# A change to a kernel

A Trainium2 kernel in raw Bass. Each change is traced through the code before it is run; then its result is given, and at the end why.

## The inputs

From the reference program:

~~~python
kernel_name = 'mk_lm_tower_d2_tok_ids1024_r4_ac0129'
~~~

The reference program's inputs, by name, type and shape:

~~~text
x: int32 [16, 256]
L0_tok_emb_table: float32 [64, 179]
L0_tok_proj_w: float32 [77, 2112]
L0_tok_proj_b: float32 [77]
L0_tok_window: float32 [64]
L0_attn_Wq: float32 [256, 256]
L0_attn_bq: float32 [256]
L0_attn_Wk: float32 [256, 256]
L0_attn_bk: float32 [256]
L0_attn_Wv: float32 [256, 256]
L0_attn_bv: float32 [256]
L0_ffn_weight: float32 [256, 256]
L1_attn_Wq: float32 [16, 16, 256]
L1_attn_bq: float32 [16, 16]
L1_attn_Wk: float32 [16, 16, 256]
L1_attn_bk: float32 [16, 16]
L1_attn_Wv: float32 [16, 16, 256]
L1_attn_bv: float32 [16, 16]
L1_ffn_w_freq_real: float32 [256, 256]
L1_ffn_w_freq_imag: float32 [256, 256]
L1_ffn_bias: float32 [256]
~~~

## The kernel

This version passes the check below. Parts that the changes do not touch are left out, as marked.

~~~python
from contextlib import ExitStack
import numpy as np
import concourse.bass as bass
from concourse import mybir
F32 = mybir.dt.float32
BF16 = mybir.dt.bfloat16
I32 = mybir.dt.int32
ALU = mybir.AluOpType
ACT = mybir.ActivationFunctionType
AX = mybir.AxisListType
P = 128
NB, L, D = 16, 256, 256
NT = L // P
NK = D // P
H, HD = 16, 16
HALF = H // 2
J = 4
G = H // J
VW = HD + 1
SLOT = 32
ONE = HD
Q_PARTS = (0, 1, 2, 0, 1, 0)
K_PARTS = (0, 0, 0, 1, 1, 2)
STACK = len(Q_PARTS) * HD
SHIFT = 2
FULL = STACK + SHIFT
M = 128
V, NFFT = 64, 64
NFR = L // NFFT + 1
NFQ = NFFT // 2 + 1
PAIRS = NB * NFR // 2
DE = 179
DS = D - DE
EPS = 1e-5
ITERS = 6
U, NU = 2, 4
EW = P + HD
NEG = -1e30
def build(nc, t):
    ctx = ExitStack()
    with ctx:
        def sb(name, shape, dt=F32, where=None):
            return (where or ctx).enter_context(nc.sbuf_tensor(name, shape, dt))
        def sem(name):
            return ctx.enter_context(nc.semaphore(name))
        def scratch(name, shape, dt=F32):
            return nc.dram_tensor(name, shape, dt, kind="Internal").ap()
        k2_dram = scratch("k2_scratch", [NB, P, H * M])
        tok_parts = [scratch(f"tok_parts{n}", [NB, 2, 3, H * HD, L], BF16) for n in range(2)]
# ... lines 50 to 54 left out
        half = sb("half", [P, 4])
        passed = sb("passed", [P, 4])
# ... lines 57 to 61 left out
        bv = [sb(f"bv{n}", [P, D]) for n in range(2)]
        wt = sb("wt", [P, NK, D])
        wf = sb("wf", [P, NK, D])
        bf = sb("bf", [P, D])
        mask = sb("mask", [P, 2, 2 * P], BF16)
        identb = sb("identb", [P, P], BF16)
# ... lines 68 to 72 left out
        yT = sb("yT", [P, NK, L])
        ps = ctx.enter_context(nc.psum_tensor("ps", [P, 8, 512], F32))
        def bank(n, k=1):
            return ps[:, n, :] if k == 1 else ps[:, n:n + k, :]
# ... lines 77 to 84 left out
        with ExitStack() as tmp:
# ... lines 86 to 119 left out
            FPB = PAIRS // 8
            NTILE = NB * NT
            with nc.Block() as block:
                @block.sync
                def _(sp):
                    for dst, src in ((ids_fr[:], t["ids_fr"]), (iota_r[:], t["iota"].partition_broadcast(NFFT)),
                                     (iota_c[:], t["iota_c"]), (dft[:], t["dft"]), (window[:], t["window"])):
                        sp.dma_start(dst, src).then_inc(in_ids, 16)
                    for dst, src in ((wp[:], t["wp"]), (emb[:], t["emb"]), (interp[:], t["interp"]),
                                     (proj[PAIRS:PAIRS + 1, 0, :], t["proj_b"]), (proj[PAIRS:PAIRS + 1, 1, :], t["zero"])):
                        sp.dma_start(dst, src).then_inc(in_tok, 16)
                    for dst, src in ((ident[:], t["ident"]), (half[:], t["half"]),
                                     (mask32[:], t["mask"])):
                        sp.dma_start(dst, src).then_inc(in_rest, 16)
                    sp.wait_ge(in_rest, 16 * (3 + 6 * 2 + 1))
                @block.gpsimd
                def _(pool):
                    pool.wait_ge(habs_ready, 1)
                    pool.partition_all_reduce(hsum[:], habs[:], P, bass.bass_isa.ReduceOp.add).then_inc(hsum_ready, 1)
# ... lines 139 to 258 left out
        qstk = sb("qstk", [P, H, L], BF16)
        kstk = sb("kstk", [P, H, L], BF16)
        xT = sb("xT", [P, G, L])
        xden = sb("xden", [P, NT, H])
        xo = sb("xo", [P, NT, D])
        def ln_statistics(dve, b, q, chain, ready):
            for i in range(NT):
                dve.bn_stats(stats[:, i, :], h[:, b * NT + i, :]).then_inc(chain, 1)
            dve.wait_ge(chain, q * NT + NT)
            dve.tensor_copy(passed[:], half[:])
            for i in range(NT):
                dve.bn_aggr(mv[:, i, :], stats[:, i, :]).then_inc(ready, 1)
        def ln_rstd(pool, q, statistics, chain, ready):
            pool.wait_ge(statistics, q * NT + NT)
            pool.tensor_tensor(rstd[:], mv[:, :, 1], half[:, 2:4], ALU.add).then_inc(chain, 1)
            pool.wait_ge(chain, q + 1)
            pool.tensor_tensor(rstd[:], rstd[:], half[:, 0:2], ALU.pow).then_inc(ready, 1)
        def ln_scale(dve, b, q, rstd_ready, ready):
            dve.wait_ge(rstd_ready, q + 1)
            for i in range(NT):
                dve.tensor_scalar(y[:, i, :], h[:, b * NT + i, :], mv[:, i, 0:1], rstd[:, i:i + 1],
                                  ALU.subtract, ALU.mult).then_inc(ready, 1)
# ... lines 281 to 286 left out
        def project(pe, n, vbank, ready):
            for out, w in ((1, wq[n]), (2, wk[n])):
                for a in range(2):
                    for k in range(NK):
                        last = pe.matmul(bank(out)[:, a * L:(a + 1) * L], w[:, k, a * P:(a + 1) * P], yT[:, k, :],
                                         start=k == 0, stop=k == NK - 1)
            last.then_inc(ready, 1)
            for i in range(NT):
                for k in range(NK):
                    last = pe.matmul(bank(vbank)[:, i * D:(i + 1) * D], yT[:, k, i * P:(i + 1) * P], wv[n][:, k, :],
                                     start=k == 0, stop=k == NK - 1)
            last.then_inc(ready, 1)
# ... lines 299 to 304 left out
        def split_qk(dve, q, q32, parts, rest, ready, chain, done):
            dve.wait_ge(ready, q * 4 + 4)
            dve.tensor_tensor(rest[:], q32[:], parts[:, :, 0], ALU.subtract)
            dve.tensor_tensor(parts[:, :, 1], q32[:], parts[:, :, 0], ALU.subtract).then_inc(chain, 1)
            dve.wait_ge(chain, q + 1)
            dve.tensor_tensor(parts[:, :, 2], rest[:], parts[:, :, 1], ALU.subtract).then_inc(done, 1)
        def store_parts(sp, dram, tile, stored):
            sp.dma_start(dram.rearrange("a x (c p) l -> p (a x c) l", p=P), tile.rearrange("p a x c l -> p (a x c) l"))\
              .then_inc(stored, 16)
        def load_stack(sp, dram, stack, which, loaded):
            for n, part in enumerate(which):
                sp.dma_start(stack[n * HD:(n + 1) * HD], dram[part].rearrange("(h d) l -> d h l", d=HD)).then_inc(loaded, 16)
        def heads_to_tokens(pe, first, ready):
            for i in range(NT):
                for g in range(G):
                    last = pe.transpose(bank(first + i)[:, g * P:(g + 1) * P], xT[:, g, i * P:(i + 1) * P], ident[:])
            last.then_inc(ready, 1)
        def attention_out(dve, b, first, xo_ps, chain, done):
            dve.wait_ge(xo_ps, b + 1)
            out = bank(first, 2).rearrange("p t (h s) -> p t h s", s=SLOT)
            dve.reciprocal(xden[:], out[:, :, :, ONE]).then_inc(chain, 1)
            dve.wait_ge(chain, b * 2 + 1)
            dve.tensor_tensor(xo[:].rearrange("p t (h d) -> p t h d", d=HD), out[:, :, :, 0:HD],
                              xden[:].unsqueeze(3).to_broadcast([P, NT, H, HD]), ALU.mult).then_inc(chain, 1)
            dve.wait_ge(chain, b * 2 + 2)
            rows = bass.ds(b * NT, NT)
            dve.tensor_tensor(h[:, rows, :], h[:, rows, :], xo[:], ALU.add).then_inc(done, 1)
        def heads(ap, width=HD):
            return ap.rearrange("p (h w) -> p h w", w=width)
# ... lines 334 to 341 left out
            nmax = sb("nmax", [P, H], F32, tmp)
# ... lines 343 to 359 left out
            def pipeline(eng, step):
                for b in range(-3, 1):
                    step(b)
                with eng.Fori(1, NB - 3) as b:
                    step(b)
                for b in range(NB - 3, NB + 1):
                    step(b)
            def has(c):
                return not isinstance(c, int) or 0 <= c < NB
            with nc.Block() as block:
                @block.sync
                def _(sp):
                    sp.sem_inc(k2_stored, 16)
                    sp.sem_inc(parts_stored, 16)
                    sp.sem_inc(lm_stored, 16)
                    def step(b):
                        if has(b + 1):
                            c = b + 1
                            sp.wait_ge(parts_done, c + 1)
                            store_parts(sp, tok_parts[0][c], parts[:], parts_stored)
                            sp.wait_ge(lmparts_done, c + 1)
                            store_parts(sp, lm_parts[c], lmparts[:], lm_stored)
                            if has(b):
                                sp.wait_ge(s_ps, c)
                            sp.wait_ge(lm_stored, c * 16 + 32)
                            for a, which in ((0, Q_PARTS), (1, K_PARTS)):
                                load_stack(sp, lm_parts[c, a], lmstk[:, a], which, lm_loaded)
                        if has(b):
                            sp.wait_ge(k2_done, b + 1)
                            sp.dma_start(k2_dram[b], k2[:].rearrange("p h m -> p (h m)")).then_inc(k2_stored, 16)
                    pipeline(sp, step)
                    sp.wait_ge(k2_stored, 16 * NB + 16)
                    sp.wait_ge(parts_stored, 16 * NB + 16)
# ... lines 393 to 409 left out
                    def step(b):
                        if has(b + 3):
                            ln_rstd(pool, b + 3, ln_stat, pow_step, ln_rstd_done)
                        if has(b + 1):
                            landmarks(b + 1)
                        if has(b):
                            pool.wait_ge(rinv_done, b + 1)
                            pool.wait_ge(k2_stored, b * 16 + 16)
                            pool.tensor_tensor(k2[:], expo[:], rinv[:].unsqueeze(2).to_broadcast([P, H, M]),
                                               ALU.mult).then_inc(k2_done, 1)
# ... lines 420 to 520 left out
        with ExitStack() as tmp:
            va = sb("va", [P, NT, H, VW], F32, tmp)
# ... lines 523 to 525 left out
            nparts = sb("nparts", [P, SHIFT, 3, H], BF16, tmp)
# ... lines 527 to 547 left out
            LAST = ITERS - 1
            NSTK = 16 * (4 * len(Q_PARTS) + 1)
# ... lines 550 to 557 left out
            def batches(eng, ahead_first, both):
                ahead_first()
                with eng.Fori(0, NB // 2 - 1) as pair:
                    both(pair * 2, 0, True)
                    both(pair * 2 + 1, 1, True)
                both(NB - 2, 0, True)
                both(NB - 1, 1, False)
            with nc.Block() as block:
                @block.sync
                def _(sp):
                    def load(b, x):
                        load_stack(sp, tok_parts[0][b, 0], qstk, Q_PARTS, stk_loaded)
                        load_stack(sp, tok_parts[0][b, 1], kstk, K_PARTS, stk_loaded)
                        load_stack(sp, lm_parts[b, 0], qlstk, Q_PARTS, stk_loaded)
                        load_stack(sp, lm_parts[b, 1], klstk, K_PARTS, stk_loaded)
                        sp.dma_start(va[:].rearrange("p t h w -> p (t h w)"), vall[:, b, :]).then_inc(stk_loaded, 16)
# ... lines 574 to 717 left out
                def _(pe):
                    def logits(b, g):
                        if g > 0:
                            pe.wait_ge(nmax_done, b * G + g)
                        for j in range(J):
                            head = g * J + j
                            pe.matmul(bank(j)[:, 0:L], qlstk[0:STACK, head, :], kstk[0:STACK, head, :], start=True, stop=True)
                            for i in range(NT):
                                last = pe.matmul(bank(j)[:, L + i * P:L + (i + 1) * P],
                                                 qstk[0:STACK, head, i * P:(i + 1) * P], klstk[0:STACK, head, :],
                                                 start=True, stop=True)
                        last.then_inc(s_ps, 1)
# ... lines 730 to 761 left out
                    def first():
                        pe.wait_ge(clear, 2)
                        pe.wait_ge(stk_loaded, NSTK)
                        for g in range(G):
                            logits(0, g)
# ... lines 767 to 772 left out
                    def both(b, x, more):
                        for half_ in range(2):
# ... lines 775 to 783 left out
                            for k in range(ITERS):
# ... lines 785 to 793 left out
                                if more and half_ == 0 and k < G:
                                    if k == 0:
                                        pe.wait_ge(stk_loaded, (b + 2) * NSTK)
                                    logits(b + 1, k)
                                if more and half_ == 0 and k == G:
# ... lines 799 to 825 left out
                        last.then_inc(x_ps, 1)
                        pe.wait_ge(xT_done, b + 1)
                        heads_to_tokens(pe, 2, xo_ps)
                        pe.wait_ge(h_done, b + 1)
                    batches(pe, first, both)
        with ExitStack() as tmp:
# ... lines 832 to 835 left out
            va = [sb(f"va1{x}", [P, NT, H, SLOT], F32, tmp) for x in range(2)]
            nmax = sb("nmax1", [P, NT, H], F32, tmp)
# ... lines 838 to 840 left out
            pT = sb("pT", [P, 2, J, W3], F32, tmp)
            res = sb("res", [P, NT, D], F32, tmp)
# ... lines 843 to 852 left out
            def batches(eng, first_half, second_half):
                first_half(None, 0, 0, 0)
                with eng.Fori(0, NB // 2 - 1) as pair:
                    for x in range(2):
                        b = pair * 2 + x
                        first_half(b, b + 1, 1 - x, b * 3 + 2)
                        second_half(b, x, b * 3 + 4)
                first_half(NB - 2, NB - 1, 1, NB * 3 - 4)
                second_half(NB - 2, 0, NB * 3 - 2)
                first_half(NB - 1, None, 0, 0)
                second_half(NB - 1, 1, NB * 3 - 1)
            with nc.Block() as block:
                @block.sync
                def _(sp):
                    sp.sem_inc(stored, 16)
                    sp.sem_inc(parts_stored, 16)
                    def load(c):
                        sp.wait_ge(parts_done, c + 1)
                        store_parts(sp, tok_parts[1][c], parts[:], parts_stored)
                        if not isinstance(c, int) or c > 0:
                            sp.wait_ge(st_ps, c * G)
                        sp.wait_ge(parts_stored, c * 16 + 32)
                        load_stack(sp, tok_parts[1][c, 0], qstk, Q_PARTS, stk_loaded)
                        load_stack(sp, tok_parts[1][c, 1], kstk, K_PARTS, stk_loaded)
                    def first_half(b, c, x, n):
                        if b is not None:
                            sp.wait_ge(nrow_done, b + 1)
                            sp.dma_start(shift1[b].rearrange("x c h l -> (x c h) l"), nrow[:]).then_inc(nrow_stored, 16)
                            sp.wait_ge(nrow_stored, b * 16 + 16)
                            for i in range(NT):
                                sp.dma_start(qstk[STACK:FULL, :, i * P:(i + 1) * P], shift1[b, :, i]).then_inc(shift_loaded, 16)
                        if c is not None:
                            load(c)
                    def second_half(b, x, n):
                        sp.wait_ge(res_done, b + 1)
                        sp.dma_start(t["out"][b].rearrange("(t p) d -> p t d", p=P), res[:]).then_inc(stored, 16)
                    batches(sp, first_half, second_half)
                    sp.wait_ge(stored, 16 * NB + 16)
                @block.gpsimd
                def _(pool):
                    def first_half(b, c, x, n):
                        if c is not None:
                            for i in range(2):
                                ln_rstd(pool, n + i, ln_stat, pow_step, ln_rstd_done)
                    def second_half(b, x, n):
                        ln_rstd(pool, n, ln_stat, pow_step, ln_rstd_done)
                    batches(pool, first_half, second_half)
                @block.scalar
                def _(act):
                    def copy_yT(n):
                        act.wait_ge(yT_ps, n + 1)
                        act.activation(yT[:].rearrange("p k m -> p (k m)"), bank(0), ACT.Copy).then_inc(yT_done, 1)
                    def exponentials(b, g):
                        act.wait_ge(st_ps, b * G + g + 1)
                        act.activation(pT[:, g % 2], bank(4, 4)[:, :, 0:W3], ACT.Exp, scale=0.25).then_inc(exp_done, 1)
                    def copy_out(b, g):
                        act.wait_ge(pv_ps, b * G + g + 1)
                        act.activation(xT[:, g, :], bank(3)[:, 0:L], ACT.Copy).then_inc(xT_done, 1)
                    def first_half(b, c, x, n):
                        if c is not None:
                            copy_yT(n)
                            copy_yT(n + 1)
                        if b is not None:
                            act.wait_ge(nrow_ps, b + 1)
                            act.activation(nrow[:], bank(4)[0:SHIFT * NT * H, 0:P // 2].bitcast(BF16), ACT.Copy).then_inc(nrow_done, 1)
                        if c is not None:
                            act.wait_ge(qkv_ps, c * 2 + 1)
                            act.wait_ge(parts_stored, c * 16 + 16)
                            copy_qk(act, 1, q32, parts, qk_done)
                    def second_half(b, x, n):
                        exponentials(b, 0)
                        for g in range(G):
                            if g + 1 < G:
                                exponentials(b, g + 1)
                            copy_out(b, g)
                        copy_yT(n)
                    batches(act, first_half, second_half)
                @block.vector
                def _(dve):
                    for x in range(2):
                        dve.memset(va[x][:], 0.0).then_inc(clear, 1)
                        dve.wait_ge(clear, x + 1)
                        dve.memset(va[x][:, :, :, ONE:ONE + 1], 1.0)
                    dve.memset(kstk[STACK:P], 1.0)
                    dve.memset(npad[:], 0.0).then_inc(clear, 1)
                    def maxima(b, g):
                        if b is None:
                            return
                        dve.wait_ge(s_ps, b * G + g + 1)
                        cols = nmax[:, :, g * J:(g + 1) * J]
                        dve.tensor_reduce(cols[:, 0, :], bank(4, 4)[:, :, 0:P], axis=AX.X, op=ALU.max, negate=True)
                        dve.tensor_reduce(cols[:, 1, :], bank(4, 4)[:, :, P:W3], axis=AX.X, op=ALU.max,
                                          negate=True).then_inc(nmax_done, 1)
                    def first_half(b, c, x, n):
                        if c is not None:
                            ln_statistics(dve, c, n, ln_step, ln_stat)
                        maxima(b, 0)
                        if c is not None:
                            ln_scale(dve, c, n, ln_rstd_done, y_done)
                        maxima(b, 1)
                        if c is not None:
                            rows = bass.ds(c * NT, NT)
                            dve.wait_ge(ffn_ps, c + 1)
                            dve.tensor_tensor(h[:, rows, :], h[:, rows, :], bank(1).rearrange("p (t d) -> p t d", t=NT),
                                              ALU.add).then_inc(ffn_done, 1)
                            dve.wait_ge(ffn_done, c + 1)
                            dve.tensor_copy(passed[:], half[:])
                            ln_statistics(dve, c, n + 1, ln_step, ln_stat)
                        maxima(b, 2)
                        if c is not None:
                            ln_scale(dve, c, n + 1, ln_rstd_done, y_done)
                        maxima(b, 3)
                        if b is not None:
                            dve.wait_ge(nmax_done, b * G + G)
                            dve.tensor_copy(nparts[:, 0], nmax[:]).then_inc(npart_step, 1)
                            dve.wait_ge(npart_step, b + 1)
                            dve.tensor_tensor(nparts[:, 1], nmax[:], nparts[:, 0], ALU.subtract).then_inc(nparts_done, 1)
                        if c is not None:
                            split_qk(dve, c, q32, parts, rest, qk_done, split_step, parts_done)
                            dve.wait_ge(qkv_ps, c * 2 + 2)
                            for i in range(NT):
                                dve.tensor_tensor(va[x][:, i, :, 0:HD], heads(bank(0)[:, i * D:(i + 1) * D]), heads(bv[1][:]),
                                                  ALU.add).then_inc(v_done, 1)
                    def second_half(b, x, n):
                        rows = bass.ds(b * NT, NT)
                        attention_out(dve, b, 4, xo_ps, out_step, h_done)
                        dve.wait_ge(h_done, b + 1)
                        dve.tensor_copy(passed[:], half[:])
                        ln_statistics(dve, b, n, ln_step, ln_stat)
                        ln_scale(dve, b, n, ln_rstd_done, y_done)
                        dve.wait_ge(stored, b * 16 + 16)
                        dve.tensor_tensor(res[:], h[:, rows, :], bf[:].unsqueeze(1).to_broadcast([P, NT, D]),
                                          ALU.add).then_inc(bias_done, 1)
                        dve.wait_ge(bias_done, b + 1)
                        dve.wait_ge(four_ps, b + 1)
                        dve.tensor_tensor(res[:], res[:], bank(1).rearrange("p (t d) -> p t d", t=NT),
                                          ALU.add).then_inc(res_done, 1)
                    batches(dve, first_half, second_half)
                @block.tensor
                def _(pe):
                    pe.wait_ge(clear, 3)
                    def features(n):
                        pe.wait_ge(y_done, (n + 1) * NT)
                        transpose_y(pe, yT_ps)
                        pe.wait_ge(yT_done, n + 1)
                    def ffn(w, ready):
                        for i in range(NT):
                            for k in range(NK):
                                last = pe.matmul(bank(1)[:, i * D:(i + 1) * D], yT[:, k, i * P:(i + 1) * P], w[:, k, :],
                                                 start=k == 0, stop=k == NK - 1)
                        last.then_inc(ready, 1)
                    def logits(b, g, transposed):
                        left, right = (kstk, qstk) if transposed else (qstk, kstk)
                        rows = slice(0, FULL if transposed else STACK)
                        if transposed:
                            if g == 0:
                                pe.wait_ge(shift_loaded, (b + 1) * (16 * NT))
                                pe.wait_ge(nrow_done, b + 1)
                            else:
                                pe.wait_ge(exp_done, b * G + g)
                        elif g == 0:
                            pe.wait_ge(stk_loaded, (b + 1) * NSTK1)
                        else:
                            pe.wait_ge(nmax_done, b * G + g)
                        for j in range(J):
                            pe.matmul(bank(4 + j)[:, 0:2 * P], identb[:], mask[:, int(transposed), :], start=True, stop=False)
                            for c, (q, k) in enumerate(((0, 0), (1, 1), (1, 0))):
                                l, r = (k, q) if transposed else (q, k)
                                last = pe.matmul(bank(4 + j)[:, c * P:(c + 1) * P], left[rows, g * J + j, l * P:(l + 1) * P],
                                                 right[rows, g * J + j, r * P:(r + 1) * P], start=False, stop=c == 2)
                        last.then_inc(st_ps if transposed else s_ps, 1)
                    def weighted_values(b, g, x):
                        pe.wait_ge(exp_done, b * G + g + 1)
                        if g > 0:
                            pe.wait_ge(xT_done, b * G + g)
                        for j in range(J):
                            out = bank(3)[SLOT * j:SLOT * (j + 1), :]
                            v = [va[x][:, i, g * J + j, :] for i in range(NT)]
                            pe.matmul(out[:, 0:P], v[0], pT[:, g % 2, j, 0:P], start=True, stop=True)
                            pe.matmul(out[:, P:L], v[0], pT[:, g % 2, j, 2 * P:W3], start=True, stop=False)
                            last = pe.matmul(out[:, P:L], v[1], pT[:, g % 2, j, P:2 * P], start=False, stop=True)
                        last.then_inc(pv_ps, 1)
                    def first_half(b, c, x, n):
                        if b is not None:
                            logits(b, 0, False)
                        if c is not None:
                            features(n)
                        if b is not None:
                            logits(b, 1, False)
                        if c is not None:
                            ffn(wt, ffn_ps)
                        if b is not None:
                            logits(b, 2, False)
                        if c is not None:
                            features(n + 1)
                        if b is not None:
                            logits(b, 3, False)
                            pe.wait_ge(nparts_done, b + 1)
                            pe.transpose(bank(4)[:, 0:P // 2].bitcast(BF16), npad[:], identb[:]).then_inc(nrow_ps, 1)
                        if c is not None:
                            project(pe, 1, 0, qkv_ps)
                    def second_half(b, x, n):
                        logits(b, 0, True)
                        for g in range(G):
                            if g + 1 < G:
                                logits(b, g + 1, True)
                            weighted_values(b, g, x)
                        pe.wait_ge(xT_done, b * G + G)
                        heads_to_tokens(pe, 4, xo_ps)
                        features(n)
                        ffn(wf, four_ps)
                    batches(pe, first_half, second_half)
def host_arrays(inputs):
# ... lines 1066 to 1097 left out
    out["half"] = np.tile(np.array([-0.5, -0.5, EPS, EPS], f), (P, 1))
# ... lines 1099 to 1117 left out
def kernel(**inputs):
# ... lines 1119 to 1122 left out
    t = {name: nc.dram_tensor(f"in_{name}", a.shape, mybir.dt.from_np(a.dtype), kind="ExternalInput").ap()
         for name, a in arrays.items()}
    t["out"] = nc.dram_tensor("out", (NB, L, D), F32, kind="ExternalOutput").ap()
# ... lines 1126 to 1129 left out
~~~

## The check

Each version is built for the chip and then run in the instruction-level simulator with its race detector on. The run must end, and the outputs must be finite and agree with the reference within bounds. A version can fail by a data race, a semaphore race, a deadlock, NaN or inf, wrong values, a read of memory that it has not written, or a refusal by the build. The simulator fills memory that was never written with NaN and refuses most reads of bytes that still belong to an earlier tile.

## Change 1, to the kernel above

~~~diff
--- before.py
+++ after.py
@@ -833,12 +833,13 @@
             parts = sb("partsb", [P, 2, 3, 2, L], BF16, tmp)
             rest = sb("restb", [P, 2, 2, L], F32, tmp)
             W3 = 3 * P
+            PR = H // 2
             va = [sb(f"va1{x}", [P, NT, H, SLOT], F32, tmp) for x in range(2)]
-            nmax = sb("nmax1", [P, NT, H], F32, tmp)
+            nmax = sb("nmax1", [P, 3, H], F32, tmp)
             npad = sb("npad", [P, P], BF16, tmp)
             nparts = npad[:, 0:SHIFT * NT * H].rearrange("p (x c h) -> p x c h", x=SHIFT, c=NT)
             nrow = sb("nrow1", [SHIFT * NT * H, P], BF16, tmp)
-            pT = sb("pT", [P, 2, J, W3], F32, tmp)
+            pT = sb("pT", [P, 2, 2, W3], F32, tmp)
             res = sb("res", [P, NT, D], F32, tmp)
             names = ("ln_stat", "ln_rstd_done", "y_done", "ln_step", "pow_step", "yT_ps", "yT_done", "ffn_ps",
                      "ffn_done", "qkv_ps", "qk_done", "v_done", "split_step", "parts_done", "parts_stored",
@@ -850,83 +851,98 @@
              nrow_ps, nrow_done, nrow_stored, shift_loaded, st_ps, exp_done, pv_ps, xT_done, xo_ps, out_step,
              h_done, clear, four_ps, bias_done, res_done, stored) = (sem("tl_" + n) for n in names)
             NSTK1 = 16 * 2 * len(Q_PARTS)
-            def batches(eng, first_half, second_half):
-                first_half(None, 0, 0, 0)
+            def pipeline(eng, step):
+                step(-1, 1)
+                step(0, 0)
                 with eng.Fori(0, NB // 2 - 1) as pair:
-                    for x in range(2):
-                        b = pair * 2 + x
-                        first_half(b, b + 1, 1 - x, b * 3 + 2)
-                        second_half(b, x, b * 3 + 4)
-                first_half(NB - 2, NB - 1, 1, NB * 3 - 4)
-                second_half(NB - 2, 0, NB * 3 - 2)
-                first_half(NB - 1, None, 0, 0)
-                second_half(NB - 1, 1, NB * 3 - 1)
+                    step(pair * 2 + 1, 1)
+                    step(pair * 2 + 2, 0)
+                step(NB - 1, 1)
+                step(NB, 0)
+            def has(c):
+                return not isinstance(c, int) or 0 <= c < NB
+            def layernorms(b):
+                if isinstance(b, int) and b <= 0:
+                    return None, 2 * b + 2, 2 * b + 3
+                n = 3 * b + 1 if not isinstance(b, int) or b < NB else 3 * NB - 1
+                return n, n + 1, n + 2
+            def pair_banks(u):
+                return bank(4 + 2 * (u % 2), 2)
             with nc.Block() as block:
                 @block.sync
                 def _(sp):
                     sp.sem_inc(stored, 16)
                     sp.sem_inc(parts_stored, 16)
-                    def load(c):
-                        sp.wait_ge(parts_done, c + 1)
-                        store_parts(sp, tok_parts[1][c], parts[:], parts_stored)
-                        if not isinstance(c, int) or c > 0:
-                            sp.wait_ge(st_ps, c * G)
-                        sp.wait_ge(parts_stored, c * 16 + 32)
-                        load_stack(sp, tok_parts[1][c, 0], qstk, Q_PARTS, stk_loaded)
-                        load_stack(sp, tok_parts[1][c, 1], kstk, K_PARTS, stk_loaded)
-                    def first_half(b, c, x, n):
-                        if b is not None:
+                    def step(b, x):
+                        if has(b):
                             sp.wait_ge(nrow_done, b + 1)
                             sp.dma_start(shift1[b].rearrange("x c h l -> (x c h) l"), nrow[:]).then_inc(nrow_stored, 16)
                             sp.wait_ge(nrow_stored, b * 16 + 16)
                             for i in range(NT):
                                 sp.dma_start(qstk[STACK:FULL, :, i * P:(i + 1) * P], shift1[b, :, i]).then_inc(shift_loaded, 16)
-                        if c is not None:
-                            load(c)
-                    def second_half(b, x, n):
-                        sp.wait_ge(res_done, b + 1)
-                        sp.dma_start(t["out"][b].rearrange("(t p) d -> p t d", p=P), res[:]).then_inc(stored, 16)
-                    batches(sp, first_half, second_half)
+                        if has(b - 1):
+                            sp.wait_ge(res_done, b)
+                            sp.dma_start(t["out"][b - 1].rearrange("(t p) d -> p t d", p=P), res[:]).then_inc(stored, 16)
+                        if has(b + 1):
+                            sp.wait_ge(parts_done, b + 2)
+                            store_parts(sp, tok_parts[1][b + 1], parts[:], parts_stored)
+                            if has(b):
+                                sp.wait_ge(st_ps, b * PR + PR)
+                            sp.wait_ge(parts_stored, (b + 1) * 16 + 32)
+                            load_stack(sp, tok_parts[1][b + 1, 0], qstk, Q_PARTS, stk_loaded)
+                            load_stack(sp, tok_parts[1][b + 1, 1], kstk, K_PARTS, stk_loaded)
+                    pipeline(sp, step)
                     sp.wait_ge(stored, 16 * NB + 16)
                 @block.gpsimd
                 def _(pool):
-                    def first_half(b, c, x, n):
-                        if c is not None:
-                            for i in range(2):
-                                ln_rstd(pool, n + i, ln_stat, pow_step, ln_rstd_done)
-                    def second_half(b, x, n):
-                        ln_rstd(pool, n, ln_stat, pow_step, ln_rstd_done)
-                    batches(pool, first_half, second_half)
+                    def step(b, x):
+                        four, tern, attn = layernorms(b)
+                        if has(b - 1):
+                            ln_rstd(pool, four, ln_stat, pow_step, ln_rstd_done)
+                        if has(b + 1):
+                            ln_rstd(pool, tern, ln_stat, pow_step, ln_rstd_done)
+                            ln_rstd(pool, attn, ln_stat, pow_step, ln_rstd_done)
+                    pipeline(pool, step)
                 @block.scalar
                 def _(act):
                     def copy_yT(n):
                         act.wait_ge(yT_ps, n + 1)
                         act.activation(yT[:].rearrange("p k m -> p (k m)"), bank(0), ACT.Copy).then_inc(yT_done, 1)
-                    def exponentials(b, g):
-                        act.wait_ge(st_ps, b * G + g + 1)
-                        act.activation(pT[:, g % 2], bank(4, 4)[:, :, 0:W3], ACT.Exp, scale=0.25).then_inc(exp_done, 1)
+                    def exponentials(b, u):
+                        if has(b):
+                            act.wait_ge(st_ps, b * PR + u + 1)
+                            act.activation(pT[:, u % 2], pair_banks(u)[:, :, 0:W3], ACT.Exp, scale=0.25).then_inc(exp_done, 1)
                     def copy_out(b, g):
-                        act.wait_ge(pv_ps, b * G + g + 1)
-                        act.activation(xT[:, g, :], bank(3)[:, 0:L], ACT.Copy).then_inc(xT_done, 1)
-                    def first_half(b, c, x, n):
-                        if c is not None:
-                            copy_yT(n)
-                            copy_yT(n + 1)
-                        if b is not None:
+                        if has(b):
+                            act.wait_ge(pv_ps, b * PR + 2 * g + 2)
+                            act.activation(xT[:, g, :], bank(3)[:, 0:L], ACT.Copy).then_inc(xT_done, 1)
+                    def step(b, x):
+                        four, tern, attn = layernorms(b)
+                        if has(b - 1):
+                            copy_yT(four)
+                        if has(b):
                             act.wait_ge(nrow_ps, b + 1)
                             act.activation(nrow[:], bank(4)[0:SHIFT * NT * H, 0:P // 2].bitcast(BF16), ACT.Copy).then_inc(nrow_done, 1)
-                        if c is not None:
-                            act.wait_ge(qkv_ps, c * 2 + 1)
-                            act.wait_ge(parts_stored, c * 16 + 16)
+                        if has(b + 1):
+                            copy_yT(tern)
+                        for u in range(3):
+                            exponentials(b, u)
+                        copy_out(b, 0)
+                        exponentials(b, 3)
+                        if has(b + 1):
+                            copy_yT(attn)
+                        exponentials(b, 4)
+                        if has(b + 1):
+                            act.wait_ge(qkv_ps, (b + 1) * 2 + 1)
+                            act.wait_ge(parts_stored, (b + 1) * 16 + 16)
                             copy_qk(act, 1, q32, parts, qk_done)
-                    def second_half(b, x, n):
-                        exponentials(b, 0)
-                        for g in range(G):
-                            if g + 1 < G:
-                                exponentials(b, g + 1)
-                            copy_out(b, g)
-                        copy_yT(n)
-                    batches(act, first_half, second_half)
+                        copy_out(b, 1)
+                        exponentials(b, 5)
+                        exponentials(b, 6)
+                        copy_out(b, 2)
+                        exponentials(b, 7)
+                        copy_out(b, 3)
+                    pipeline(act, step)
                 @block.vector
                 def _(dve):
                     for x in range(2):
@@ -935,133 +951,154 @@
                         dve.memset(va[x][:, :, :, ONE:ONE + 1], 1.0)
                     dve.memset(kstk[STACK:P], 1.0)
                     dve.memset(npad[:], 0.0).then_inc(clear, 1)
-                    def maxima(b, g):
-                        if b is None:
-                            return
-                        dve.wait_ge(s_ps, b * G + g + 1)
-                        cols = nmax[:, :, g * J:(g + 1) * J]
-                        dve.tensor_reduce(cols[:, 0, :], bank(4, 4)[:, :, 0:P], axis=AX.X, op=ALU.max, negate=True)
-                        dve.tensor_reduce(cols[:, 1, :], bank(4, 4)[:, :, P:W3], axis=AX.X, op=ALU.max,
-                                          negate=True).then_inc(nmax_done, 1)
-                    def first_half(b, c, x, n):
-                        if c is not None:
-                            ln_statistics(dve, c, n, ln_step, ln_stat)
-                        maxima(b, 0)
-                        if c is not None:
-                            ln_scale(dve, c, n, ln_rstd_done, y_done)
-                        maxima(b, 1)
-                        if c is not None:
-                            rows = bass.ds(c * NT, NT)
-                            dve.wait_ge(ffn_ps, c + 1)
-                            dve.tensor_tensor(h[:, rows, :], h[:, rows, :], bank(1).rearrange("p (t d) -> p t d", t=NT),
+                    def maxima(b, *pairs):
+                        if has(b):
+                            for u in pairs:
+                                dve.wait_ge(s_ps, b * PR + u + 1)
+                                dve.tensor_reduce(nmax[:, :, 2 * u:2 * u + 2].rearrange("p c j -> p j c"),
+                                                  pair_banks(u)[:, :, 0:W3].rearrange("p j (c n) -> p j c n", c=3),
+                                                  axis=AX.X, op=ALU.max, negate=True).then_inc(nmax_done, 1)
+                    def step(b, x):
+                        four, tern, attn = layernorms(b)
+                        if has(b - 1):
+                            attention_out(dve, b - 1, 1, xo_ps, out_step, h_done)
+                        maxima(b, 0, 1)
+                        if has(b - 1):
+                            dve.wait_ge(h_done, b)
+                            dve.tensor_copy(passed[:], half[:])
+                            ln_statistics(dve, b - 1, four, ln_step, ln_stat)
+                        maxima(b, 2, 3)
+                        if has(b - 1):
+                            ln_scale(dve, b - 1, four, ln_rstd_done, y_done)
+                        maxima(b, 4, 5)
+                        if has(b + 1):
+                            ln_statistics(dve, b + 1, tern, ln_step, ln_stat)
+                        maxima(b, 6, 7)
+                        if has(b):
+                            dve.wait_ge(nmax_done, b * PR + PR)
+                            dve.tensor_tensor(nmax[:, 1], nmax[:, 1], nmax[:, 2], ALU.min).then_inc(npart_step, 1)
+                            dve.wait_ge(npart_step, b * 2 + 1)
+                            dve.tensor_copy(nparts[:, 0], nmax[:, 0:2]).then_inc(npart_step, 1)
+                            dve.wait_ge(npart_step, b * 2 + 2)
+                            dve.tensor_tensor(nparts[:, 1], nmax[:, 0:2], nparts[:, 0], ALU.subtract).then_inc(nparts_done, 1)
+                        if has(b + 1):
+                            if has(b - 1):
+                                dve.wait_ge(yT_ps, four + 1)
+                            ln_scale(dve, b + 1, tern, ln_rstd_done, y_done)
+                        if has(b - 1):
+                            dve.wait_ge(stored, b * 16)
+                            dve.tensor_tensor(res[:], h[:, bass.ds((b - 1) * NT, NT), :],
+                                              bf[:].unsqueeze(1).to_broadcast([P, NT, D]), ALU.add).then_inc(bias_done, 1)
+                            dve.wait_ge(bias_done, b)
+                            dve.wait_ge(four_ps, b)
+                            dve.tensor_tensor(res[:], res[:], bank(1).rearrange("p (t d) -> p t d", t=NT),
+                                              ALU.add).then_inc(res_done, 1)
+                        if has(b + 1):
+                            rows = bass.ds((b + 1) * NT, NT)
+                            dve.wait_ge(ffn_ps, b + 2)
+                            dve.tensor_tensor(h[:, rows, :], h[:, rows, :], bank(2).rearrange("p (t d) -> p t d", t=NT),
                                               ALU.add).then_inc(ffn_done, 1)
-                            dve.wait_ge(ffn_done, c + 1)
+                            dve.wait_ge(ffn_done, b + 2)
                             dve.tensor_copy(passed[:], half[:])
-                            ln_statistics(dve, c, n + 1, ln_step, ln_stat)
-                        maxima(b, 2)
-                        if c is not None:
-                            ln_scale(dve, c, n + 1, ln_rstd_done, y_done)
-                        maxima(b, 3)
-                        if b is not None:
-                            dve.wait_ge(nmax_done, b * G + G)
-                            dve.tensor_copy(nparts[:, 0], nmax[:]).then_inc(npart_step, 1)
-                            dve.wait_ge(npart_step, b + 1)
-                            dve.tensor_tensor(nparts[:, 1], nmax[:], nparts[:, 0], ALU.subtract).then_inc(nparts_done, 1)
-                        if c is not None:
-                            split_qk(dve, c, q32, parts, rest, qk_done, split_step, parts_done)
-                            dve.wait_ge(qkv_ps, c * 2 + 2)
+                            ln_statistics(dve, b + 1, attn, ln_step, ln_stat)
+                            ln_scale(dve, b + 1, attn, ln_rstd_done, y_done)
+                            split_qk(dve, b + 1, q32, parts, rest, qk_done, split_step, parts_done)
+                            dve.wait_ge(qkv_ps, (b + 1) * 2 + 2)
                             for i in range(NT):
-                                dve.tensor_tensor(va[x][:, i, :, 0:HD], heads(bank(0)[:, i * D:(i + 1) * D]), heads(bv[1][:]),
-                                                  ALU.add).then_inc(v_done, 1)
-                    def second_half(b, x, n):
-                        rows = bass.ds(b * NT, NT)
-                        attention_out(dve, b, 4, xo_ps, out_step, h_done)
-                        dve.wait_ge(h_done, b + 1)
-                        dve.tensor_copy(passed[:], half[:])
-                        ln_statistics(dve, b, n, ln_step, ln_stat)
-                        ln_scale(dve, b, n, ln_rstd_done, y_done)
-                        dve.wait_ge(stored, b * 16 + 16)
-                        dve.tensor_tensor(res[:], h[:, rows, :], bf[:].unsqueeze(1).to_broadcast([P, NT, D]),
-                                          ALU.add).then_inc(bias_done, 1)
-                        dve.wait_ge(bias_done, b + 1)
-                        dve.wait_ge(four_ps, b + 1)
-                        dve.tensor_tensor(res[:], res[:], bank(1).rearrange("p (t d) -> p t d", t=NT),
-                                          ALU.add).then_inc(res_done, 1)
-                    batches(dve, first_half, second_half)
+                                dve.tensor_tensor(va[1 - x][:, i, :, 0:HD], heads(bank(0)[:, i * D:(i + 1) * D]),
+                                                  heads(bv[1][:]), ALU.add).then_inc(v_done, 1)
+                    pipeline(dve, step)
                 @block.tensor
                 def _(pe):
                     pe.wait_ge(clear, 3)
                     def features(n):
                         pe.wait_ge(y_done, (n + 1) * NT)
                         transpose_y(pe, yT_ps)
+                    def ffn(n, out, w, ready):
                         pe.wait_ge(yT_done, n + 1)
-                    def ffn(w, ready):
                         for i in range(NT):
                             for k in range(NK):
-                                last = pe.matmul(bank(1)[:, i * D:(i + 1) * D], yT[:, k, i * P:(i + 1) * P], w[:, k, :],
+                                last = pe.matmul(bank(out)[:, i * D:(i + 1) * D], yT[:, k, i * P:(i + 1) * P], w[:, k, :],
                                                  start=k == 0, stop=k == NK - 1)
                         last.then_inc(ready, 1)
-                    def logits(b, g, transposed):
+                    def block_logits(u, transposed, ready):
                         left, right = (kstk, qstk) if transposed else (qstk, kstk)
                         rows = slice(0, FULL if transposed else STACK)
-                        if transposed:
-                            if g == 0:
+                        for j in range(2):
+                            out = pair_banks(u)[:, j, :]
+                            pe.matmul(out[:, 0:2 * P], identb[:], mask[:, int(transposed), :], start=True, stop=False)
+                            for c, (q, k) in enumerate(((0, 0), (1, 1), (1, 0))):
+                                l, r = (k, q) if transposed else (q, k)
+                                last = pe.matmul(out[:, c * P:(c + 1) * P], left[rows, 2 * u + j, l * P:(l + 1) * P],
+                                                 right[rows, 2 * u + j, r * P:(r + 1) * P], start=False, stop=c == 2)
+                        last.then_inc(ready, 1)
+                    def logits(b, *pairs):
+                        if has(b):
+                            for u in pairs:
+                                if u == 0:
+                                    pe.wait_ge(stk_loaded, (b + 1) * NSTK1)
+                                if u >= 2:
+                                    pe.wait_ge(nmax_done, b * PR + u - 1)
+                                block_logits(u, False, s_ps)
+                    def transposed_logits(b, u):
+                        if has(b) and u < PR:
+                            if u == 0:
                                 pe.wait_ge(shift_loaded, (b + 1) * (16 * NT))
                                 pe.wait_ge(nrow_done, b + 1)
-                            else:
-                                pe.wait_ge(exp_done, b * G + g)
-                        elif g == 0:
-                            pe.wait_ge(stk_loaded, (b + 1) * NSTK1)
-                        else:
-                            pe.wait_ge(nmax_done, b * G + g)
-                        for j in range(J):
-                            pe.matmul(bank(4 + j)[:, 0:2 * P], identb[:], mask[:, int(transposed), :], start=True, stop=False)
-                            for c, (q, k) in enumerate(((0, 0), (1, 1), (1, 0))):
-                                l, r = (k, q) if transposed else (q, k)
-                                last = pe.matmul(bank(4 + j)[:, c * P:(c + 1) * P], left[rows, g * J + j, l * P:(l + 1) * P],
-                                                 right[rows, g * J + j, r * P:(r + 1) * P], start=False, stop=c == 2)
-                        last.then_inc(st_ps if transposed else s_ps, 1)
-                    def weighted_values(b, g, x):
-                        pe.wait_ge(exp_done, b * G + g + 1)
-                        if g > 0:
-                            pe.wait_ge(xT_done, b * G + g)
-                        for j in range(J):
-                            out = bank(3)[SLOT * j:SLOT * (j + 1), :]
-                            v = [va[x][:, i, g * J + j, :] for i in range(NT)]
-                            pe.matmul(out[:, 0:P], v[0], pT[:, g % 2, j, 0:P], start=True, stop=True)
-                            pe.matmul(out[:, P:L], v[0], pT[:, g % 2, j, 2 * P:W3], start=True, stop=False)
-                            last = pe.matmul(out[:, P:L], v[1], pT[:, g % 2, j, P:2 * P], start=False, stop=True)
-                        last.then_inc(pv_ps, 1)
-                    def first_half(b, c, x, n):
-                        if b is not None:
-                            logits(b, 0, False)
-                        if c is not None:
-                            features(n)
-                        if b is not None:
-                            logits(b, 1, False)
-                        if c is not None:
-                            ffn(wt, ffn_ps)
-                        if b is not None:
-                            logits(b, 2, False)
-                        if c is not None:
-                            features(n + 1)
-                        if b is not None:
-                            logits(b, 3, False)
+                            if u >= 2:
+                                pe.wait_ge(exp_done, b * PR + u - 1)
+                            block_logits(u, True, st_ps)
+                    def weighted_values(b, x, u):
+                        if has(b):
+                            pe.wait_ge(exp_done, b * PR + u + 1)
+                            if u % 2 == 0 and u > 0:
+                                pe.wait_ge(xT_done, b * G + u // 2)
+                            for j in range(2):
+                                head = 2 * u + j
+                                slot = SLOT * (head % J)
+                                out = bank(3)[slot:slot + SLOT, :]
+                                v = [va[x][:, i, head, :] for i in range(NT)]
+                                pe.matmul(out[:, 0:P], v[0], pT[:, u % 2, j, 0:P], start=True, stop=True)
+                                pe.matmul(out[:, P:L], v[0], pT[:, u % 2, j, 2 * P:W3], start=True, stop=False)
+                                last = pe.matmul(out[:, P:L], v[1], pT[:, u % 2, j, P:2 * P], start=False, stop=True)
+                            last.then_inc(pv_ps, 1)
+                    def step(b, x):
+                        four, tern, attn = layernorms(b)
+                        if has(b - 1):
+                            pe.wait_ge(xT_done, b * G)
+                            if has(b):
+                                pe.wait_ge(qk_done, (b + 1) * 4)
+                            heads_to_tokens(pe, 1, xo_ps)
+                        logits(b, 0, 1, 2, 3, 4, 5)
+                        if has(b - 1):
+                            if has(b):
+                                pe.wait_ge(v_done, (b + 1) * NT)
+                            features(four)
+                        logits(b, 6, 7)
+                        if has(b - 1):
+                            ffn(four, 1, wf, four_ps)
+                        if has(b):
                             pe.wait_ge(nparts_done, b + 1)
                             pe.transpose(bank(4)[:, 0:P // 2].bitcast(BF16), npad[:], identb[:]).then_inc(nrow_ps, 1)
-                        if c is not None:
-                            project(pe, 1, 0, qkv_ps)
-                    def second_half(b, x, n):
-                        logits(b, 0, True)
-                        for g in range(G):
-                            if g + 1 < G:
-                                logits(b, g + 1, True)
-                            weighted_values(b, g, x)
-                        pe.wait_ge(xT_done, b * G + G)
-                        heads_to_tokens(pe, 4, xo_ps)
-                        features(n)
-                        ffn(wf, four_ps)
-                    batches(pe, first_half, second_half)
+                        if has(b + 1):
+                            if has(b) and not has(b - 1):
+                                pe.wait_ge(v_done, (b + 1) * NT)
+                                pe.wait_ge(qk_done, (b + 1) * 4)
+                            features(tern)
+                            ffn(tern, 2, wt, ffn_ps)
+                        transposed_logits(b, 0)
+                        transposed_logits(b, 1)
+                        for u in range(PR):
+                            weighted_values(b, x, u)
+                            transposed_logits(b, u + 2)
+                            if has(b + 1) and u == 1:
+                                features(attn)
+                            if has(b + 1) and u == 2:
+                                pe.wait_ge(yT_done, attn + 1)
+                                if has(b - 1):
+                                    pe.wait_ge(res_done, b)
+                                project(pe, 1, 0, qkv_ps)
+                    pipeline(pe, step)
 def host_arrays(inputs):
     f = np.float32
     a = {k: np.asarray(v) for k, v in inputs.items()}
~~~

### Trace

1. The diff, hunk by hunk.
- Buffers: `PR = 8` pairs; `nmax` becomes [P,3,H]; `pT` becomes [P,2,2,W3]; `pair_banks(u)` gives banks 4-5 for even u and 6-7 for odd u.
- Driver: `pipeline` runs step -1..16, `layernorms` numbers the norms, `has` guards.
- SP: shift rows, output b-1, parts b+1.
- Pool: norms four, tern, attn.
- ACT: exponentials by pair, `copy_out` per four heads, three `copy_yT`.
- DVE: maxima by pair in three blocks, a `min`, `attention_out` from banks 1-2, the ffn addend from bank 2.
- PE: `features` loses its `yT_done` wait, `ffn` gains it; logits by pair; heads to tokens in banks 1-2.

2. Trips and parity. Steps -1 and 0 come first, then `pair` 0..6 gives 1..14, then 15 and 16. The x arguments 1,0,1,0,...,1,0 equal b's parity. DVE fills `va[1 - x]` for b+1 and PE reads `va[x]` for b, so the two agree. In the loop b is 1..14, so b-1 and b+1 lie in 0..15 and `has` returning true there is sound.

3. Norm numbering. Step -1 uses 0,1; step 0 uses 2,3; step 1 uses 4,5,6; step 14 uses 43,44,45; step 15 has four = 46; step 16 has 3*16-1 = 47. Total 48, without gaps. DVE, Pool, ACT and PE all take them in the order four, tern, attn, so `q * NT + NT`, `n + 1` and `(n + 1) * NT` match their increments. `3 * b + 1` puts the integer on the left of a loop expression; the printed lines show no such product, and the builder's treatment is not visible, so no verdict hangs on it.

4. Are maxima right? Block 0 is query half 0, blocks 1 and 2 are query half 1 with keys 1 and 0. `negate=True` stores negated maxima, so `ALU.min` of columns 1 and 2 is the negative of the larger maximum, as the old single reduce over P:W3 gave. Output view [P,2,3] matches input [P,2,3,128] reduced on X, with only one PSUM input. The `min` follows the wait `b * PR + PR`; `npart_step` rises twice per batch, matching `b*2+1` and `b*2+2`. Overwriting `npad` before PE's previous transpose is done is excluded: `s_ps` of the current batch comes later on PE, whose matmuls complete in program order, as the Trainium skill's TensorE page states.

5. Banks 4-7. Logits u=2 waits `nmax_done` b*8+1, so maxima 0 has left its banks; u=7 waits b*8+6, so maxima 5 has. u=0,1 come after the previous batch's `weighted_values` 6 and 7, which waited for all eight exponentials. The bank 4 transpose waits `nparts_done`, hence all maxima; `transposed_logits(b, 0)` waits `nrow_done`, so ACT has read bank 4. Transposed u=2 waits `exp_done` b*8+1. Does the third block add to old data? The mask matmul with `start=True` clears the bank's bits, and block 2 then overwrites, which the PSUM page of the Trainium skill supports.

6. `pT` has two slots. Exponential u waits for transposed u, which PE issues after `weighted_values(u-2)`; order on PE makes the slot free. Bank 3: an even u>0 waits `xT_done` b*4+u/2; copy g waits `b*8+2g+2`, after both pairs. For u=0 the previous batch's four copies were awaited by `xT_done, b * G`. `xT` itself is rewritten only after `pv_ps`, later on PE than `heads_to_tokens`.

7. Bank 0. Does losing the wait in `features` let a transpose overwrite unread data? four is followed by `ffn(four...)` waiting `yT_done`; tern likewise; attn is followed by `yT_done, attn + 1` before `project`, which writes V to bank 0. The next four waits `v_done` (b+1)*2 beforehand; at b=0 the special branch waits it before tern. At step 16 no new V exists. `yT` is rewritten only after a later `yT_ps`, hence after earlier readers on PE.

8. Banks 1 and 2. `heads_to_tokens` waits `qk_done` (b+1)*4, so ACT has read Q and K (`copy_qk` is left out; `split_qk` shows four increments a batch). `ffn(four)` into bank 1 and `ffn(tern)` into bank 2 follow `features(four)`, whose `y_done` comes after `attention_out` on DVE, which waited `h_done`. At b=0 the branch waits `qk_done` 4 before bank 2 is reused. `project` waits `res_done, b` for bank 1; bank 2 is free because attn's `y_done` follows `ffn_done`.

9. `y`, `mv`, `rstd`. `ln_scale` four follows the prior step's `qkv_ps` wait, later than the attn transposes; tern waits `yT_ps, four + 1`; attn follows `ffn_ps`. For `mv`, Pool's read finished before `ln_rstd_done`, which each scale awaits before the next statistics. Pool rewrites `rstd` only after the next `bn_aggr` increments, and those sit behind the previous scale on the strictly FIFO DVE queue, with a chain wait between.

10. DMA. `load_stack` of b+1 waits `st_ps` b*8+8, all readers of `qstk` and `kstk`. Shift rows of b wait `nrow_done`, later than the transposed logits of b-1. `nrow` is rewritten after b-1's `st_ps`, which followed `shift_loaded` and so the stored copy. `res`: `stored, b * 16` at b=1 is met by the preset 16, at b=2 by store 0, at b=16 by 256, with store 14 landed. No further store can be under way at these waits, nor for `parts_stored`, whose ACT threshold is (b+1)*16+16.

11. Can a middle trip block? PE logits to u=5 need only maxima 0..3, which DVE does before `ln_scale` four. Then features four, ACT's copy, logits 6-7 after maxima 4-5. DVE reaches nparts, PE transposes, ACT copies `nrow`, SP loads the shift before its `res_done` wait. tern goes on while `four_ps` is given before it. Later: W0, T2, W1, T3, attn; ACT does exp 2, copy 0, exp 3, copy attn; W2 needs copy 0. T4 and `project` precede ACT's exp 4 and `copy_qk`; W3 then copy 1; W4 needs copy 1; W5, T7, copy 2, W6, exp 7, W7, copy 3. No cycle appears.

12. First reads. `va[x]` at batch 0 follows `v_done` 2, and the ones column the `clear` waits. At b=-1 only tern, attn and `project` run. Step 16 stores output 15, and the final `stored` wait of 272 matches. Every column of `nmax` is written by the eight reduces before `min`.

13. The riskiest new access is bank 1 and 2 shared among projection, head transposes and both ffn results; `pe.wait_ge(qk_done, (b + 1) * 4)` and `pe.wait_ge(res_done, b)` close it. No fault was found; the left product on a loop expression stays a small unknown. The forecast is a pass.

Verdict before the run: it passes the check (chance of passing: 84 in 100).

### Result

The version failed with a data race.

~~~text
PsumBankConflict: PSUM bank conflict (core 0): PE WRITE(ps) and the earlier DVE READ(ps) both use PSUM bank 1, partitions 0-31, and nothing orders them: the earlier instruction is DVE instruction #4557 and engine PE is only synchronized with DVE instructions through #4555.
Prior Instruction I-8217 : DVE TensorTensor wait:S[tl_four_ps]>=15 out=[dt.float32@res_set:[[512, 128], [1, 512]]] in=[dt.float32@res_set:[[512, 128], [1, 512]], dt.float32@ps_set+512:[[4096, 128], [1, 512]]] op=AluOpType.add  update:S[tl_res_done]++1
Current Instruction I-9348 :  PE Matmult wait:S[tl_xT_done]>=64 out=[dt.float32@ps_set+512:[[4096, 128], [1, 128]]] in=[dt.float32@ident_set:[[128, 128], [1, 128]], dt.float32@xT_set:[[1024, 128], [1, 128]]] start_tensor_calc=True stop_tensor_calc=True is_transpose=True tile_size=(128, 128) tile_position=(0, 0) 
~~~

## Trying a fix

The DVE read waits `four_ps` >= 15, so it is the final add of `res` for output 14, in step 15, from bank 1. The PE write waits `xT_done` >= 64, so it is `heads_to_tokens(pe, 1, xo_ps)` in step 16. PE's last wait on DVE before it, `nparts_done` 16, precedes that add. The change moved the head transposes to bank 1 and put `res_done, b` only before `project`, under `has(b + 1)`. Step 14 is the last to run it, so 15 is never awaited; trace step 8 overlooked this. Step 16 also skips `qk_done`. The transposes need `res_done` 15. An `else` on the existing `has(b)` test supplies it exactly there; earlier steps are covered by `project`. Bank 0 at the tail is closed by `v_done` 32 and by the `yT_done` 47 that step 15's `ffn` awaits, bank 2 by step 15's `y_done`.

~~~diff
--- before.py
+++ after.py
@@ -1069,4 +1069,6 @@
                             if has(b):
                                 pe.wait_ge(qk_done, (b + 1) * 4)
+                            else:
+                                pe.wait_ge(res_done, b - 1)
                             heads_to_tokens(pe, 1, xo_ps)
                         logits(b, 0, 1, 2, 3, 4, 5)
~~~

In step 16 PE now waits for `res_done` 15, which the reported add raises, before it writes bank 1. That add needs `four_ps` 15, given in step 15, and `stored` 240, reached with output 13, so no cycle arises. Increment 16 comes later on DVE, behind `xo_ps`. Only the tail after the transposes is untried: norm 47, its ffn and output 15, whose counts agree. Wrong values remain a small risk. Chance of passing: 91 in 100.

The patched version passed the check.

The run confirms that the added wait removes the reported conflict and that the tail completes; the patched version was not run on a chip. The patch cures the fault. "Only the tail after the transposes is untried: norm 47, its ffn and output 15" is short: `attention_out` of batch 15 was untried too. It puts the last head transposes behind that `res` addition, and that missing order is the fault itself. A wait for `res_done` 15 on PE in step 15, after `ffn(four, 1, wf, four_ps)`, would also order the two (not run).

## Why change 1 failed

Two engines that use one bank and quadrant of PSUM must be ordered, whichever comes first: the Trainium skill's PSUM page says that the hardware does not arbitrate, so the hazard is real on a chip. Eight pairs of PE work lie between, so an actual overlap there is unlikely (not run).

Before the change the head transposes went to banks 4 and 5. The next write of bank 1 was an `ffn`, behind `features` and its `y_done` wait, and DVE raised that `y_done` after the earlier `res` addition.

The trace in hindsight. Step 8 went wrong: it took "`project` waits `res_done, b` for bank 1" as holding in every step, and step 13 named that line again as the closing one. The `qk_done` wait of step 8 is skipped in step 16 as well, but harmlessly, since PE had already waited for 64 in step 15, which covers the last Q and K. Substituting 15 and 16 into PE's `step` would have shown `heads_to_tokens` with no wait on the `res` addition of output 14.

Step 7 did consider step 16, but for bank 0 only. Step 9 also gave a reason that fails at the end: `ln_scale` for four at step 16 does not follow a `qkv_ps` wait in step 15, which has none. DVE's `four_ps` wait in step 15 closes that reuse of `y` instead. The integer-left product left open in step 3 was accepted, since the program ran.

To carry over. When a software pipeline is guarded by `has(...)`, rerun the reuse of each bank and buffer in the first and final steps and list the waits that vanish with the skipped stage. A wait attached to `project` still covers later steps for the reads that it counted, but a read that comes after the last such wait needs another ordering before its bank is written again.
